# A change to a kernel

A Trainium2 kernel in Tile for eight cores. Each change is traced through the code before it is run; then its result is given, and at the end why.

## The inputs

From the reference program:

~~~python
kernel_name = 'mk_adaln_d1_jaxref_r8_30023c'
~~~

The reference program's inputs, by name, type and shape, before any split over the cores:

~~~text
L0_attn_inputs: bfloat16 [2, 1024, 512]
L0_attn_conv_w: bfloat16 [3, 512, 384]
L0_attn_conv_b: bfloat16 [384]
L0_attn_wq: bfloat16 [128, 16, 64]
L0_attn_bq: bfloat16 [16, 64]
L0_attn_wk: bfloat16 [128, 16, 64]
L0_attn_bk: bfloat16 [16, 64]
L0_attn_wv: bfloat16 [128, 16, 64]
L0_attn_bv: bfloat16 [16, 64]
L0_attn_wo: bfloat16 [16, 64, 128]
L0_attn_bo: bfloat16 [128]
L0_attn_proj_w: bfloat16 [128, 512]
L0_attn_proj_b: bfloat16 [512]
L0_ffn_base_w: bfloat16 [512, 512]
L0_ffn_base_b: bfloat16 [512]
L0_ffn_A: bfloat16 [64, 512]
L0_ffn_B: bfloat16 [16, 512, 64]
L0_ffn_router_w: bfloat16 [16, 512]
L0_c: bfloat16 [2, 512]
L0_wmod: bfloat16 [512, 3072]
~~~

## The kernel

This version passes the check below.

~~~python
import numpy as np
import concourse.bass as bass
from concourse import mybir
BF = mybir.dt.bfloat16
F32 = mybir.dt.float32
OP = mybir.AluOpType
AF = mybir.ActivationFunctionType
AX = mybir.AxisListType
NEG = -1e30
EPS = 1e-5
ALL = ("core_a", "core_b", "hbm")
def input_shard_spec():
    return {
        "L0_wmod": (None, ALL),
        "L0_ffn_B": (ALL, None, None),
        "L0_ffn_base_w": (ALL, None),
    }
def kernel(tc, ins, outs):
    nc = tc.nc
    ins = {k: v[:] for k, v in ins.items()}
    out = outs[0][:].flatten_outer_dims()
    x_d = ins["L0_attn_inputs"].flatten_outer_dims()
    with (
        tc.sbuf_pool(name="w", bufs=1) as wp,
        tc.sbuf_pool(name="a", bufs=2) as ap_,
        tc.psum_pool(name="ps", bufs=1) as pp,
        tc.tile_pool(name="dr", bufs=1, space=bass.MemoryType.DRAM) as dp,
    ):
        def W(name, shape, dt=BF):
            return wp.tile(shape, dt, name=name)
        def PS(tag, shape, dt=F32):
            return pp.tile(shape, dt, name=tag, tag=tag)
        def T(name, shape, dt=BF):
            return ap_.tile(shape, dt, name=name)
        def DR(name, shape, dt=BF):
            return dp.tile(shape, dt, name=name)
        everym = W("everym", [128, 8, 6], F32)
        everw = W("everw", [128, 8, 768])
        every = W("every", [128, 2, 8, 512])
        with tc.collective(
            replica_groups=[list(range(8))], shared_outs=[everym[:], everw[:], every[:]], sems=8
        ) as cc:
            with tc.manual_schedule(engines={mybir.EngineType.PE, mybir.EngineType.SP}):
                build(tc, nc, ins, out, x_d, W, PS, T, DR, everym, everw, every, cc)
def build(tc, nc, ins, out, x_d, W, PS, T, DR, everym, everw, every, cc):
    g = nc.gpsimd
    pe = nc.tensor
    ve = nc.vector
    ac = nc.scalar
    ac.preload_act_table_set("natural_log_exp_and_others")
    c_sb = W("c_sb", [128, 2, 4])
    ac.dma_start(out=c_sb[:], in_=ins["L0_c"].rearrange("b (p k) -> p b k", p=128))
    wm = W("wm", [128, 4, 384])
    wm_d = ins["L0_wmod"].rearrange("(p k) n -> p k n", p=128)
    ac.dma_start(out=wm[:, 0:2], in_=wm_d[:, 0:2])
    pid = nc.sync.partition_id()
    x_sb = W("x_sb", [128, 2, 512])
    for b in range(2):
        nc.sync.dma_start(out=x_sb[:, b], in_=x_d[bass.ds(pid * 256 + b * 128, 128), :])
    nc.sync.dma_start(out=wm[:, 2:4], in_=wm_d[:, 2:4])
    cw = W("cw", [128, 3, 4, 384])
    cw_d = ins["L0_attn_conv_w"].rearrange("t (k p) n -> p t k n", p=128)
    nc.sync.dma_start(out=cw[:, 1], in_=cw_d[:, 1])
    xh = W("xh", [2, 512])
    nc.sync.dma_start(out=xh[0:1, :], in_=x_d[bass.ds((pid * 256 + 2047) % 2048, 1), :])
    nc.sync.dma_start(out=xh[1:2, :], in_=x_d[bass.ds((pid * 256 + 256) % 2048, 1), :])
    tab = np.zeros((8, 8), np.float32)
    tab[:, 0:2] = 1.0
    tab[[0, 4], 0] = 0.0
    tab[[3, 7], 1] = 0.0
    for r in range(8):
        for j in range(3):
            if (3 * r + j) // 4 in (1, 4):
                tab[r, 2 + 2 * j:4 + 2 * j] = 1.0
    tab_d = nc.inline_tensor(tab.reshape(1, 64), name="core_table")
    hm = W("hm", [128, 64], F32)
    ac.dma_start(out=hm[:], in_=tab_d[0:1, :].broadcast_to([128, 64]))
    late_loads = []
    def late(**kw):
        late_loads.append(nc.sync.dma_start(**kw))
    late(out=cw[:, 2], in_=cw_d[:, 2])
    late(out=cw[:, 0], in_=cw_d[:, 0])
    wq = W("wq", [128, 1024])
    wk = W("wk", [128, 1024])
    wv = W("wv", [128, 1024])
    late(out=wq[:], in_=ins["L0_attn_wq"].rearrange("d h e -> d (h e)"))
    late(out=wk[:], in_=ins["L0_attn_wk"].rearrange("d h e -> d (h e)"))
    Bm = W("Bm", [128, 4, 2, 64])
    B_d = ins["L0_ffn_B"].rearrange("e (c p) r -> e p c r", p=128)
    for e in range(2):
        late(out=Bm[:, :, e], in_=B_d[e])
    bw = W("bw", [64, 512])
    late(out=bw[:], in_=ins["L0_ffn_base_w"])
    late(out=wv[:], in_=ins["L0_attn_wv"].rearrange("d h e -> d (h e)"))
    rows = W("rows", [36, 128])
    g.dma_start(out=rows[0:3, :], in_=ins["L0_attn_conv_b"].flatten().rearrange("(c p) -> c p", p=128))
    g.dma_start(out=rows[3:11, :], in_=ins["L0_attn_bq"].rearrange("(c h) e -> c (h e)", h=2))
    g.dma_start(out=rows[11:19, :], in_=ins["L0_attn_bk"].rearrange("(c h) e -> c (h e)", h=2))
    g.dma_start(out=rows[19:27, :], in_=ins["L0_attn_bv"].rearrange("(c h) e -> c (h e)", h=2))
    g.dma_start(out=rows[27:28, :], in_=ins["L0_attn_bo"].flatten().rearrange("(c p) -> c p", p=128))
    g.dma_start(out=rows[28:32, :], in_=ins["L0_ffn_base_b"].flatten().rearrange("(c p) -> c p", p=128))
    g.dma_start(out=rows[32:36, :], in_=ins["L0_attn_proj_b"].flatten().rearrange("(c p) -> c p", p=128))
    a2 = W("a2", [128, 512])
    late(out=a2[0:64, :], in_=ins["L0_ffn_A"])
    late(out=a2[64:128, :], in_=ins["L0_ffn_A"])
    rw = W("rw", [16, 512])
    late(out=rw[:], in_=ins["L0_ffn_router_w"])
    pw = W("pw", [128, 512])
    wo = W("wo", [128, 8, 128])
    zero = W("zero", [128, 512])
    ve.memset(zero[:], 0.0)
    def diag(name, val, base=0.0, op=OP.not_equal):
        t = W(name, [128, 128])
        ve.memset(t[:], base)
        g.affine_select(out=t[:], in_=t[:], pattern=[[-1, 128]], compare_op=op, fill=val, base=0, channel_multiplier=1)
        return t
    ident = diag("ident", 1.0)
    nident = diag("nident", -1.0)
    mq = diag("mq", NEG, op=OP.is_ge)
    vaug = [W("vaug%d" % u, [128, 8, 65]) for u in range(4)]
    for u in range(4):
        ve.memset(vaug[u][:, :, 64:65], 1.0)
    epst = W("epst", [128, 1], F32)
    ve.memset(epst[:], EPS)
    def warm(n, cols, tag="o1"):
        ps = PS(tag, [128, 512])
        for _ in range(n):
            pe.matmul(ps[:, 0:cols], zero[:, 0:128], zero[:, 0:cols], start=True, stop=True)
    warm(9, 512)
    region = tc.manual_schedule(engines={mybir.EngineType.DVE})
    region.__enter__()
    pidv = ve.partition_id()
    batch = pidv // 4
    sg = W("sg", [128, 2, 4], F32)
    ac.activation(out=sg[:], in_=c_sb[:], func=AF.Exp, scale=-1.0)
    ve.tensor_scalar(out=sg[:], in0=sg[:], scalar1=1.0, scalar2=None, op0=OP.add)
    ve.reciprocal(out=sg[:], in_=sg[:])
    sc = W("sc", [128, 2, 4])
    ve.tensor_tensor(out=sc[:], in0=sg[:], in1=c_sb[:], op=OP.mult)
    mps = PS("m0", [128, 3, 2])
    for j in range(3):
        for k in range(4):
            pe.matmul(mps[:, j, :], wm[:, k, j * 128:(j + 1) * 128], sc[:, :, k], start=(k == 0), stop=(k == 3))
    def rstd(rs, var, n):
        ac.activation(out=rs, in_=var, func=AF.Ln, bias=epst[0:n])
        ac.activation(out=rs, in_=rs, func=AF.Exp, scale=-0.5)
    def normed(dst, src, mean, rs):
        ve.tensor_scalar(out=dst, in0=src, scalar1=mean, scalar2=rs, op0=OP.subtract, op1=OP.mult)
    warm(4, 256)
    xn = W("xn", [128, 2, 512])
    mvs = []
    msg = W("msg", [128, 6], F32)
    for b in range(2):
        st = T("st", [128, 6], F32)
        mv = T("mv", [128, 2], F32)
        rs = T("rs", [128, 1], F32)
        bn = ve.bn_stats(out=st[:], in_=x_sb[:, b, :])
        if b == 1:
            ve.tensor_tensor(out=msg[:], in0=mps[:].rearrange("p j b -> p (j b)"), in1=hm[:, bass.ds(pidv * 8 + 2, 6)], op=OP.add)
            inc = cc.remote_dma_broadcast_einops(everym[:], msg[:], remote_sem=cc.sems[0], repeat="R p f -> S p R f")
            cc.wait_inc(cc.sems[0], inc, acquire=[everym[:]])
        ve.bn_aggr(out=mv[:], in_=st[:])
        rstd(rs[:], mv[:, 1:2], 128)
        mvs.append((mv, rs))
    tc.add_manual_dep(
        late_loads[0].ins, bn.ins.name,
        mybir.DependencyInfo(mybir.DependencyClass.Sync, mybir.DependencyReason.SCHED_ONLY),
        reason="keeps the DMA queues free for the modulation exchange")
    for b in range(2):
        normed(xn[:, b, :], x_sb[:, b, :], mvs[b][0][:, 0:1], mvs[b][1][:])
    xT = [[PS("s0", [128, 2, 128], BF), PS("s1", [128, 2, 128], BF)], [PS("t0", [128, 2, 128], BF), PS("t1", [128, 2, 128], BF)]]
    def xt(b, k):
        return xT[b][k // 2][:, k % 2, :]
    def x_transpose(b):
        for k in range(4):
            pe.transpose(xt(b, k), xn[:, b, k * 128:(k + 1) * 128], ident[:])
    x_transpose(0)
    ev = everym[:].rearrange("p r (j b) -> p (r j) b", b=2)
    modc = W("modc", [128, 6, 4], F32)
    ve.tensor_copy(out=modc[:].rearrange("p v k -> p (v k)"), in_=ev[:, :, bass.ds(batch, 1)].rearrange("p g o -> p (g o)"))
    hT = W("hT", [128, 4, 258])
    def modulate(b):
        for k in range(4):
            dst = hT[:, k, 1 + b * 128:129 + b * 128]
            if k < 2:
                ve.tensor_scalar(out=dst, in0=xt(b, k), scalar1=modc[:, 1, k:k + 1], scalar2=modc[:, 0, k:k + 1], op0=OP.mult, op1=OP.add)
            else:
                ac.activation(out=dst, in_=xt(b, k), func=AF.Identity, scale=modc[:, 1, k:k + 1], bias=modc[:, 0, k:k + 1])
    modulate(0)
    qkv = [W("qkv%d" % b, [128, 3, 128]) for b in range(2)]
    cps = [None, None]
    def conv(b, t, ks, tag=None):
        if tag:
            cps[b] = PS(tag, [128, 3, 128])
        for k in ks:
            for gq in range(3):
                pe.matmul(
                    cps[b][:, gq, :], cw[:, t, k, gq * 128:(gq + 1) * 128], hT[:, k, t + b * 128:t + b * 128 + 128],
                    start=bool(tag) and k == 0 and gq == 0, stop=False, skip_group_check=True)
    def conv_out(b):
        ve.tensor_tensor(out=qkv[b][:], in0=cps[b][:], in1=cols[:, 0:3].unsqueeze(2).broadcast_to([128, 3, 128]), op=OP.add)
    def ffn_weights():
        wmsg = W("wmsg", [128, 768])
        tw = PS("o1", [128, 768], BF)
        for c in range(4):
            pe.transpose(tw[:, c * 128:(c + 1) * 128], Bm[:, c].rearrange("p e r -> p (e r)"), ident[:])
        for k in range(4):
            pe.transpose(tw[:, 512 + k * 64:576 + k * 64], bw[:, k * 128:(k + 1) * 128], ident[0:64, 0:64])
        return wmsg, tw
    def ffn_weights_out(wmsg, tw):
        ve.tensor_scalar(out=wmsg[:, 0:512], in0=tw[:, 0:512], scalar1=0.5, scalar2=None, op0=OP.mult)
        ve.tensor_copy(out=wmsg[:, 512:768], in_=tw[:, 512:768])
        inc = cc.remote_dma_broadcast_einops(everw[:], wmsg[:], remote_sem=cc.sems[1], repeat="R p f -> S p R f")
        cc.wait_inc(cc.sems[1], inc, acquire=[everw[:]])
    gcol = W("gcol", [128, 4, 4])
    grow = W("grow", [128, 2, 512])
    pwg = W("pwg", [128, 512])
    gbb = grow[:, 1]
    bo2 = W("bo2", [128, 1], F32)
    AT = W("AT", [128, 4, 128])
    RT = W("RT", [128, 4, 16])
    gs = W("gs", [128, 2, 4], F32)
    ga_ = W("ga_", [128, 2, 4], F32)
    gf = W("gf", [128, 2, 4], F32)
    def gate_cols(step):
        gates = modc[:, 2:6:3, :]
        if step == 0:
            ve.tensor_scalar(out=gs[:], in0=gates, scalar1=0.0, scalar2=2.0, op0=OP.is_ge, op1=OP.mult)
        elif step == 1:
            ve.scalar_tensor_tensor(out=ga_[:], in0=gs[:], scalar=-1.0, in1=gates, op0=OP.add, op1=OP.mult)
        elif step == 2:
            ve.tensor_scalar(out=ga_[:], in0=ga_[:], scalar1=0.25, scalar2=None, op0=OP.max)
        elif step == 3:
            ve.scalar_tensor_tensor(out=gf[:], in0=gs[:], scalar=-1.0, in1=ga_[:], op0=OP.add, op1=OP.mult)
        elif step == 4:
            ve.tensor_copy(out=gcol[:, 0:2], in_=gf[:])
        else:
            ve.tensor_tensor(out=gcol[:, 2], in0=gf[:, 0], in1=cols[:, 32:36], op=OP.mult)
            ve.tensor_tensor(out=gcol[:, 3], in0=gf[:, 1], in1=cols[:, 28:32], op=OP.mult)
    def gate_rows():
        tp = PS("t0", [8, 128], BF)
        pe.transpose(tp[:], gcol[:, 0:2].rearrange("p i k -> p (i k)"), ident[:])
        r8 = W("r8", [8, 128])
        ac.copy(out=r8[:], in_=tp[:])
        rd = DR("rd", [8, 128])
        nc.sync.dma_start(out=rd[:], in_=r8[:])
        nc.sync.dma_start(
            out=grow[:], in_=rd[:].rearrange("(o i) p -> o (i p)", o=1).broadcast_to([128, 1024]).rearrange("q (i n) -> q i n", i=2))
        nc.sync.dma_start(out=pw[:], in_=ins["L0_attn_proj_w"])
        nc.sync.dma_start(out=wo[:], in_=ins["L0_attn_wo"].rearrange("h e w -> (h e) w").rearrange("(c p) w -> p c w", p=128))
    everg = W("everg", [128, 8, 768])
    def scale_ffn(part, eng=g):
        if part < 4:
            cs = slice(512 + part * 64, 576 + part * 64)
            eng.tensor_tensor(out=everg[:, :, cs], in0=everw[:, :, cs], in1=gbb.rearrange("p (j i) -> p j i", i=64), op=OP.mult)
        else:
            j = part - 4
            eng.tensor_tensor(out=everg[:, j, 0:512], in0=everw[:, j, 0:512], in1=gbb, op=OP.mult)
    def scale_proj():
        ve.tensor_tensor(out=pwg[:], in0=pw[:], in1=grow[:, 0], op=OP.mult)
    def prep_bo():
        ps = PS("m0", [128, 1])
        for c in range(8):
            pe.matmul(ps[:], wo[:, c, :], colb[:, 19 + c:20 + c], start=(c == 0), stop=(c == 7))
        ve.tensor_tensor(out=bo2[:], in0=ps[:], in1=cols[:, 27:28], op=OP.add)
    def prep_router(tag):
        tp = PS(tag, [128, 4, 144], BF)
        for k in range(4):
            pe.transpose(tp[:, k, 0:128], a2[:, k * 128:(k + 1) * 128], ident[:])
        for k in range(4):
            pe.transpose(tp[:, k, 128:144], rw[:, k * 128:(k + 1) * 128], ident[0:16, 0:16])
        return tp
    def prep_router_out(tp):
        ac.copy(out=AT[:], in_=tp[:, :, 0:128])
        ac.copy(out=RT[:], in_=tp[:, :, 128:144])
    qh = [W("qh%d" % u, [128, 4, 128]) for u in range(4)]
    kh = [W("kh%d" % u, [128, 4, 128]) for u in range(4)]
    units = [(b, hf) for b in range(2) for hf in range(2)]
    hps, vps = {}, {}
    def heads(u, tagk, tagq):
        b, hf = units[u]
        for w, src, tag in ((wk, 1, tagk), (wq, 0, tagq)):
            ps = hps[u, src] = PS(tag, [128, 4, 128])
            for i in range(4):
                c = 4 * hf + i
                pe.matmul(ps[:, i, :], w[:, c * 128:(c + 1) * 128], qkv[b][:, src, :], start=True, stop=True)
    def k_out(u):
        hf = units[u][1]
        for i in range(4):
            ac.activation(out=kh[u][:, i, :], in_=hps[u, 1][:, i, :], func=AF.Identity, bias=cols[:, 11 + 4 * hf + i:12 + 4 * hf + i])
    def q_out(u):
        hf = units[u][1]
        bias = cols[:, 3 + 4 * hf:7 + 4 * hf]
        ve.tensor_tensor(out=qh[u][:], in0=hps[u, 0][:], in1=bias.unsqueeze(2).broadcast_to([128, 4, 128]), op=OP.add)
    def v_heads(u, tag):
        b, hf = units[u]
        ps = vps[u] = PS(tag, [128, 512])
        pe.matmul(ps[:], qkv[b][:, 2, :], wv[:, hf * 512:(hf + 1) * 512], start=True, stop=True)
    def v_out(u):
        if u == 0:
            ve.tensor_copy(out=vaug[u][:, :, 0:64], in_=vps[u][:].rearrange("p (h e) -> p h e", e=64))
        else:
            ac.copy(out=vaug[u][:, :, 0:64], in_=vps[u][:].rearrange("p (h e) -> p h e", e=64))
    OT = [W("OT%d" % u, [128, 4, 128]) for u in range(4)]
    sps, tps, ms, pbs, ops = {}, {}, {}, {}, {}
    def mask_s(u):
        sps[u] = [PS("s%d" % par, [128, 4, 128]) for par in range(2)]
        for par in range(2):
            pe.matmul(sps[u][par][:], ident[:], mq[:].unsqueeze(1).broadcast_to([128, 4, 128]), start=True, stop=False, skip_group_check=True)
    def qk_s(u):
        for i in range(4):
            for par in range(2):
                r = slice(par * 64, par * 64 + 64)
                pe.matmul(sps[u][par][:, i, :], qh[u][r, i, :], kh[u][r, i, :], start=False, stop=True, skip_group_check=True)
    def max_s(u):
        ms[u] = [T("m%d" % par, [128, 4]) for par in range(2)]
        for par in range(2):
            ve.tensor_reduce(out=ms[u][par][:], in_=sps[u][par][:], op=OP.max, axis=AX.X)
    def qk_t(u):
        tps[u] = [PS("t%d" % par, [128, 4, 128]) for par in range(2)]
        for i in range(4):
            for par in range(2):
                r = slice(par * 64, par * 64 + 64)
                pe.matmul(tps[u][par][:, i, :], kh[u][r, i, :], qh[u][r, i, :], start=(i == 0), stop=False, skip_group_check=True)
    def sub_max(u):
        pbs[u] = [T("p%d" % par, [128, 4, 128]) for par in range(2)]
        for par in range(2):
            t, p = tps[u][par], pbs[u][par]
            for i in range(4):
                pe.matmul(t[:, i, :], ms[u][par][:, i:i + 1].broadcast_to([128, 128]), nident[:], start=False, stop=True, skip_group_check=True)
            ac.activation(out=p[:], in_=t[:], func=AF.Exp, scale=0.125)
    def select(u):
        for par in range(2):
            p = pbs[u][par]
            g.affine_select(out=p[:], in_=p[:], pattern=[[0, 4], [1, 128]], compare_op=OP.is_ge, fill=0.0, base=0, channel_multiplier=-1)
    def pv(u):
        tag = "ooot"[u]
        banks = [PS(tag + "%d" % par, [128, 512]) for par in range(2)]
        ov = [o[:, 0:260].rearrange("p (i e) -> p i e", e=65) for o in banks]
        ops[u] = T("o_sb", [128, 4, 2, 64]), ov, [o[:, 264:512] for o in banks]
        for par in range(2):
            for i in range(4):
                pe.matmul(ov[par][:, i, :], pbs[u][par][:, i, :], vaug[u][:, 2 * i + par, :], start=True, stop=True)
    def pv_out(u):
        o_sb, o = ops[u][:2]
        rc = [T("rc%d" % par, [128, 4, 1], F32) for par in range(2)]
        for par in range(2):
            ve.reciprocal(out=rc[par][:], in_=o[par][:, :, 64:65])
        for par in range(2):
            ve.tensor_tensor(out=o_sb[:, :, par, :], in0=o[par][:, :, 0:64], in1=rc[par][:].broadcast_to([128, 4, 64]), op=OP.mult)
    def o_t(u, tag="m0"):
        tp = ops[u, "T"] = PS(tag, [128, 4, 128], BF)
        for i in range(4):
            pe.transpose(tp[:, i, :], ops[u][0][:, i].rearrange("p a e -> p (a e)"), ident[:])
    def o_t_out(u):
        ac.copy(out=OT[u][:], in_=ops[u, "T"][:])
    out_sb = [[W("out_sb%d%d" % (b, n), [128, 256]) for n in range(2)] for b in range(2)]
    F = [dict(), dict()]
    def f_x(b):
        F[b]["x1"] = [PS("so"[b] + "%d" % n, [128, 256]) for n in range(2)]
        for n in range(2):
            x1 = F[b]["x1"][n]
            pe.matmul(x1[:], ident[:], x_sb[:, b, n * 256:(n + 1) * 256], start=True, stop=False, skip_group_check=True)
            for k in range(2):
                pe.matmul(
                    x1[:, k * 128:(k + 1) * 128], gcol[:, 2, 2 * n + k:2 * n + k + 1].broadcast_to([128, 128]), ident[:],
                    start=False, stop=False, skip_group_check=True)
    def f_wo(b, hf):
        if hf == 0:
            wps = PS("m1", [128, 512])
            F[b]["wo"] = wps[:, 0:128]
            spare["wo%d" % b] = wps[:, 264:512]
        for c in range(4 * hf, 4 * hf + 4):
            pe.matmul(F[b]["wo"], wo[:, c, :], OT[2 * b + hf][:, c % 4, :], start=(c == 0), stop=(c == 7))
    def f_wo_out(b):
        oT = F[b]["oT"] = T("oT", [128, 128])
        ac.activation(out=oT[:], in_=F[b]["wo"], func=AF.Identity, bias=bo2[:])
    def f_x1(b):
        for n in range(2):
            pe.matmul(F[b]["x1"][n][:], F[b]["oT"][:], pwg[:, n * 256:(n + 1) * 256], start=False, stop=True, skip_group_check=True)
    def f_stats(b):
        st = T("st2", [128, 2, 6], F32)
        for n in range(2):
            ve.bn_stats(out=st[:, n], in_=F[b]["x1"][n][:])
        mv2 = F[b]["mv"] = T("mv2", [128, 2], F32)
        ve.bn_aggr(out=mv2[:], in_=st[:])
    def f_rstd(b):
        rs = F[b]["rs"] = T("rs2", [128, 1], F32)
        rstd(rs[:], F[b]["mv"][:, 1:2], 128)
    def f_xn(b):
        xn2 = F[b]["xn2"] = [T("xn2%d" % n, [128, 256]) for n in range(2)]
        nm = T("nm", [128, 1], F32)
        ve.scalar_tensor_tensor(out=nm[:], in0=F[b]["mv"][:, 0:1], scalar=-1.0, in1=F[b]["rs"][:], op0=OP.mult, op1=OP.mult)
        ac.activation(out=xn2[1][:], in_=F[b]["x1"][1][:], func=AF.Identity, scale=F[b]["rs"][:], bias=nm[:])
        normed(xn2[0][:], F[b]["x1"][0][:], F[b]["mv"][:, 0:1], F[b]["rs"][:])
    def f_h2(b):
        tp = F[b]["h2T"] = [PS("t%d" % kk, [128, 2, 128], BF) for kk in range(2)]
        for k in range(4):
            pe.transpose(tp[k // 2][:, k % 2, :], F[b]["xn2"][k // 2][:, k % 2 * 128:(k % 2 + 1) * 128], ident[:])
    def f_h2_out(b):
        tp = F[b]["h2T"]
        h2 = F[b]["h2"] = T("h2", [128, 4, 128])
        for k in (0, 2, 1, 3):
            src = tp[k // 2][:, k % 2, :]
            if k < 2:
                ve.tensor_scalar(out=h2[:, k, :], in0=src, scalar1=modc[:, 4, k:k + 1], scalar2=modc[:, 3, k:k + 1], op0=OP.mult, op1=OP.add)
            else:
                ac.activation(out=h2[:, k, :], in_=src, func=AF.Identity, scale=modc[:, 4, k:k + 1], bias=modc[:, 3, k:k + 1])
    def f_router(b):
        h2 = F[b]["h2"]
        ps = PS(("m0", "t1")[b], [128, 512])
        spare["rt%d" % b] = ps[:, 264:512]
        lg, rp = F[b]["lg"], F[b]["rp"] = ps[:, 0:16], ps[:, 16:144]
        for k in (0, 2, 1, 3):
            pe.matmul(lg, h2[:, k, :], RT[:, k, :], start=(k == 0), stop=(k == 3), skip_group_check=True)
        for k in (0, 2, 1, 3):
            pe.matmul(rp, AT[:, k, :], h2[:, k, :], start=False, stop=(k == 3), skip_group_check=True)
    def f_top(b):
        top = F[b]["top"] = T("top", [128, 8], F32)
        ve.max(out=top[:], in_=F[b]["lg"])
        k1 = F[b]["k1"] = T("k1", [128, 16], F32)
        ve.tensor_scalar(out=k1[:], in0=F[b]["lg"], scalar1=top[:, 1:2], scalar2=None, op0=OP.is_ge)
        ngm = F[b]["ngm"] = T("ngm", [128, 1], F32)
        ve.tensor_scalar(out=ngm[:], in0=top[:, 0:1], scalar1=-1.0, scalar2=None, op0=OP.mult)
    def f_exp(b):
        ex = F[b]["ex"] = T("ex", [128, 16], F32)
        ac.activation(out=ex[:], in_=F[b]["lg"], func=AF.Exp, bias=F[b]["ngm"][:])
    def f_res(b):
        resT = F[b]["resT"] = T("resT", [128, 128])
        ac.copy(out=resT[:], in_=F[b]["rp"])
    def f_norm(b):
        dn = F[b]["dn"] = T("dn", [128, 1], F32)
        we = T("we", [128, 16], F32)
        ve.scalar_tensor_tensor(out=we[:], in0=F[b]["k1"][:], scalar=1e-6, in1=F[b]["ex"][:], op0=OP.add, op1=OP.mult, accum_out=dn[:])
        ve.reciprocal(out=dn[:], in_=dn[:])
    def f_combine(b):
        cmb = F[b]["cmb"] = T("cmb", [128, 16])
        ve.scalar_tensor_tensor(out=cmb[:], in0=F[b]["ex"][:], scalar=F[b]["dn"][:], in1=F[b]["k1"][:], op0=OP.mult, op1=OP.mult)
    spare = {}
    def fill(name, count):
        for _ in range(count):
            pe.matmul(spare[name], zero[:, 0:128], zero[:, 0:248], start=True, stop=True, skip_group_check=True)
    def f_base(b, n):
        x1 = F[b]["x1"][n]
        for k in range(2):
            c = 2 * n + k
            pe.matmul(x1[:, k * 128:(k + 1) * 128], gcol[:, 3, c:c + 1].broadcast_to([128, 128]), ident[:], start=False, stop=False, skip_group_check=True)
        for k in range(4):
            pe.matmul(
                x1[:], F[b]["h2"][:, k, :], everg[:, 4 * n:4 * n + 4, 512 + k * 64:576 + k * 64],
                start=False, stop=False, skip_group_check=True)
    def f_gate(b):
        F[b]["cp"] = [PS("m%d" % hf, [128, 4, 128]) for hf in range(2)]
        for hf in range(2):
            for jj in range(4):
                for i in range(2):
                    e = 8 * hf + 2 * jj + i
                    pe.matmul(F[b]["cp"][hf][64 * i:64 * i + 64, jj, :], F[b]["cmb"][:, e:e + 1].broadcast_to([128, 64]), ident[:], start=True, stop=True)
    def f_gate_out(b):
        for hf in range(2):
            F[b]["G", hf] = T("G%d" % hf, [128, 4, 128])
        rb = F[b]["resT"][:].unsqueeze(1).broadcast_to([128, 4, 128])
        cs = T("cs", [128, 4, 128])
        for q in range(2):
            ve.tensor_tensor(out=F[b]["G", 0][:, 2 * q:2 * q + 2], in0=F[b]["cp"][0][:, 2 * q:2 * q + 2], in1=rb[:, 2 * q:2 * q + 2], op=OP.mult)
        ac.copy(out=cs[:], in_=F[b]["cp"][1][:])
        ve.tensor_tensor(out=F[b]["G", 1][:], in0=cs[:], in1=rb, op=OP.mult)
    def f_y(b, n):
        cs = slice(n * 256, (n + 1) * 256)
        for j in range(8):
            pe.matmul(
                F[b]["x1"][n][:], F[b]["G", j // 4][:, j % 4, :], everg[:, j, cs],
                start=False, stop=(j == 7), skip_group_check=True)
    def f_out(b, n):
        src = F[b]["x1"][n][:]
        if n == 0:
            ve.tensor_copy(out=out_sb[b][n][:], in_=src)
        else:
            ac.copy(out=out_sb[b][n][:], in_=src)
    x_transpose(1)
    conv(0, 1, (0, 2, 1, 3), "m0")
    modulate(1)
    xnh = W("xnh", [2, 512])
    sth = W("sth", [2, 6], F32)
    mvh = W("mvh", [2, 2], F32)
    rsh = W("rsh", [2, 1], F32)
    ve.bn_stats(out=sth[:], in_=xh[:])
    ve.bn_aggr(out=mvh[:], in_=sth[:])
    rstd(rsh[:], mvh[:, 1:2], 2)
    normed(xnh[:], xh[:], mvh[:, 0:1], rsh[:])
    conv(1, 1, (0, 2, 1, 3), "o1")
    conv(0, 2, range(4))
    conv(1, 0, (0, 1))
    tph = PS("m1", [128, 4, 2], BF)
    for k in range(4):
        pe.transpose(tph[:, k, :], xnh[:, k * 128:(k + 1) * 128], ident[0:2, 0:2])
    tpb = PS("o0", [128, 36], BF)
    pe.transpose(tpb[:], rows[:], ident[0:36, 0:36])
    conv(1, 0, (2, 3))
    th = W("th", [128, 4, 2], F32)
    gate_cols(0)
    ve.tensor_tensor(out=th[:], in0=tph[:], in1=modc[:, 1].unsqueeze(2).broadcast_to([128, 4, 2]), op=OP.mult)
    gate_cols(1)
    ve.tensor_tensor(out=th[:], in0=th[:], in1=modc[:, 0].unsqueeze(2).broadcast_to([128, 4, 2]), op=OP.add)
    gate_cols(2)
    ve.tensor_tensor(out=hT[:, :, 0:258:257], in0=th[:], in1=hm[:, bass.ds(pidv * 8, 2)].unsqueeze(1).broadcast_to([128, 4, 2]), op=OP.mult)
    gate_cols(3)
    cols = W("cols", [128, 36], F32)
    ve.tensor_copy(out=cols[:], in_=tpb[:])
    gate_cols(4)
    gate_cols(5)
    conv(0, 0, range(4))
    gate_rows()
    conv_out(0)
    colb = W("colb", [128, 36])
    conv(1, 2, range(4))
    heads(0, "m1", "t1")
    conv_out(1)
    q_out(0)
    fw = ffn_weights()
    ffn_weights_out(*fw)
    region.__exit__(None, None, None)
    with tc.manual_schedule(engines={mybir.EngineType.DVE, mybir.EngineType.Activation, mybir.EngineType.Pool}):
        k_out(0)
        mask_s(0)
        qk_s(0)
        max_s(0)
        heads(1, "m1", "m0")
        k_out(1)
        q_out(1)
        qk_t(0)
        v_heads(0, "o1")
        v_out(0)
        rt = prep_router("o0")
        sub_max(0)
        select(0)
        prep_router_out(rt)
        mask_s(1)
        qk_s(1)
        max_s(1)
        heads(2, "m0", "m1")
        qk_t(1)
        v_heads(1, "o1")
        k_out(2)
        q_out(2)
        v_out(1)
        sub_max(1)
        select(1)
        scale_ffn(0)
        scale_ffn(1)
        pv(0)
        pv_out(0)
        mask_s(2)
        qk_s(2)
        max_s(2)
        o_t(0, "o0")
        o_t_out(0)
        heads(3, "m1", "m0")
        k_out(3)
        qk_t(2)
        pv(1)
        q_out(3)
        sub_max(2)
        select(2)
        scale_ffn(2)
        mask_s(3)
        pv_out(1)
        qk_s(3)
        max_s(3)
        v_heads(2, "m0")
        v_heads(3, "m1")
        v_out(2)
        v_out(3)
        o_t(1, "o1")
        o_t_out(1)
        qk_t(3)
        ve.tensor_copy(out=colb[:], in_=cols[:])
        scale_proj()
        scale_ffn(4, ve)
        scale_ffn(5, ve)
        sub_max(3)
        select(3)
        for part in (3, 7, 8, 9, 10, 11):
            scale_ffn(part)
        prep_bo()
        pv(2)
        f_wo(0, 0)
        pv_out(2)
        f_wo(0, 1)
        f_wo_out(0)
        f_x(0)
        scale_ffn(6, ve)
        f_x1(0)
        f_stats(0)
        pv(3)
        spare["t0"] = ops[3][2][0]
        pv_out(3)
        o_t(2, "m0")
        f_x(1)
        o_t_out(2)
        f_wo(1, 0)
        f_rstd(0)
        o_t(3, "m0")
        f_xn(0)
        o_t_out(3)
        fill("t0", 5)
        f_wo(1, 1)
        f_wo_out(1)
        fill("t0", 4)
        f_h2(0)
        f_h2_out(0)
        f_x1(1)
        f_stats(1)
        fill("wo1", 4)
        f_router(0)
        f_rstd(1)
        f_top(0)
        f_exp(0)
        f_xn(1)
        f_res(0)
        f_base(0, 0)
        f_norm(0)
        f_combine(0)
        f_base(0, 1)
        f_h2(1)
        f_gate(0)
        f_h2_out(1)
        f_gate_out(0)
        f_router(1)
        f_top(1)
        f_exp(1)
        f_res(1)
        f_y(0, 0)
        f_norm(1)
        f_combine(1)
        f_out(0, 0)
        f_y(0, 1)
        f_gate(1)
        f_out(0, 1)
        f_gate_out(1)
        f_base(1, 0)
        f_y(1, 0)
        f_out(1, 0)
        f_base(1, 1)
        f_y(1, 1)
        f_out(1, 1)
    pieces = []
    for b in range(2):
        parts = b + 1
        for n in range(2):
            for q in range(parts):
                pieces.append((b, slice(n * 256, (n + 1) * 256), n, slice(q * (128 // parts), (q + 1) * (128 // parts)), cc.sems[2 + len(pieces)]))
    outv = out.rearrange("(r b p) d -> b p r d", r=8, b=2)
    for arm in tc.SwitchCoreId([mybir.EngineType.Pool, mybir.EngineType.SP], n=128):
        if arm.logical % 8 != 0:
            for b, cs, n, pr, sem in pieces:
                cc.remote_dma_broadcast_einops(every[pr, b, :, cs], out_sb[b][n][pr, :], remote_sem=sem, repeat="R p f -> S p R f")
            for b, cs, n, pr, sem in pieces:
                cc.wait_inc(sem, 14, acquire=[every[pr, b, :, cs]])
        else:
            for b, cs, n, pr, sem in pieces:
                if pr.start == 0:
                    nc.sync.dma_start(out=out[b * 128:(b + 1) * 128, cs], in_=out_sb[b][n][:])
                cc.wait_inc(sem, 14, acquire=[every[pr, b, :, cs]])
                nc.sync.dma_start(out=outv[b][pr, 1:8, cs], in_=every[pr, b, 1:8, cs])
~~~

## The check

Each version is built for the chip and then run in the instruction-level simulator with its race detector on. The run must end, and the outputs must be finite and agree with the reference within bounds. A version can fail by a data race, a semaphore race, a deadlock, NaN or inf, wrong values, a read of memory that it has not written, or a refusal by the build. The simulator fills memory that was never written with NaN and refuses most reads of bytes that still belong to an earlier tile. Tile gives a tile its slot at its first write; tiles of one tag take their slots in the order in which the code first writes them, while other ready work may be reordered; a deadlock over slots is found when the kernel is built.

## Change 1, to the kernel above

~~~diff
--- before.py
+++ after.py
@@ -109,14 +109,17 @@
     wo = W("wo", [128, 8, 128])
     zero = W("zero", [128, 512])
     ve.memset(zero[:], 0.0)
-    def diag(name, val, base=0.0, op=OP.not_equal):
+    def diag(name, val, base=0.0, op=OP.not_equal, at=0):
         t = W(name, [128, 128])
         ve.memset(t[:], base)
-        g.affine_select(out=t[:], in_=t[:], pattern=[[-1, 128]], compare_op=op, fill=val, base=0, channel_multiplier=1)
+        g.affine_select(out=t[:], in_=t[:], pattern=[[-1, 128]], compare_op=op, fill=val, base=at, channel_multiplier=1)
         return t
     ident = diag("ident", 1.0)
     nident = diag("nident", -1.0)
     mq = diag("mq", NEG, op=OP.is_ge)
+    mqx = diag("mqx", NEG, op=OP.is_ge, at=-64)
+    swap = diag("swap", 1.0, at=64)
+    g.affine_select(out=swap[:], in_=swap[:], pattern=[[-1, 128]], compare_op=OP.not_equal, fill=1.0, base=-64, channel_multiplier=1)
     vaug = [W("vaug%d" % u, [128, 8, 65]) for u in range(4)]
     for u in range(4):
         ve.memset(vaug[u][:, :, 64:65], 1.0)
@@ -201,15 +204,15 @@
         ve.tensor_tensor(out=qkv[b][:], in0=cps[b][:], in1=cols[:, 0:3].unsqueeze(2).broadcast_to([128, 3, 128]), op=OP.add)
     def ffn_weights():
         wmsg = W("wmsg", [128, 768])
-        tw = PS("o1", [128, 768], BF)
+        tw = PS("o0", [128, 768], BF)
         for c in range(4):
             pe.transpose(tw[:, c * 128:(c + 1) * 128], Bm[:, c].rearrange("p e r -> p (e r)"), ident[:])
         for k in range(4):
             pe.transpose(tw[:, 512 + k * 64:576 + k * 64], bw[:, k * 128:(k + 1) * 128], ident[0:64, 0:64])
         return wmsg, tw
     def ffn_weights_out(wmsg, tw):
-        ve.tensor_scalar(out=wmsg[:, 0:512], in0=tw[:, 0:512], scalar1=0.5, scalar2=None, op0=OP.mult)
-        ve.tensor_copy(out=wmsg[:, 512:768], in_=tw[:, 512:768])
+        ac.activation(out=wmsg[:, 0:512], in_=tw[:, 0:512], func=AF.Copy, scale=0.5)
+        ac.copy(out=wmsg[:, 512:768], in_=tw[:, 512:768])
         inc = cc.remote_dma_broadcast_einops(everw[:], wmsg[:], remote_sem=cc.sems[1], repeat="R p f -> S p R f")
         cc.wait_inc(cc.sems[1], inc, acquire=[everw[:]])
     gcol = W("gcol", [128, 4, 4])
@@ -259,7 +262,7 @@
     def scale_proj():
         ve.tensor_tensor(out=pwg[:], in0=pw[:], in1=grow[:, 0], op=OP.mult)
     def prep_bo():
-        ps = PS("m0", [128, 1])
+        ps = PS("s0", [128, 1])
         for c in range(8):
             pe.matmul(ps[:], wo[:, c, :], colb[:, 19 + c:20 + c], start=(c == 0), stop=(c == 7))
         ve.tensor_tensor(out=bo2[:], in0=ps[:], in1=cols[:, 27:28], op=OP.add)
@@ -285,9 +288,7 @@
                 c = 4 * hf + i
                 pe.matmul(ps[:, i, :], w[:, c * 128:(c + 1) * 128], qkv[b][:, src, :], start=True, stop=True)
     def k_out(u):
-        hf = units[u][1]
-        for i in range(4):
-            ac.activation(out=kh[u][:, i, :], in_=hps[u, 1][:, i, :], func=AF.Identity, bias=cols[:, 11 + 4 * hf + i:12 + 4 * hf + i])
+        ac.copy(out=kh[u][:], in_=hps[u, 1][:])
     def q_out(u):
         hf = units[u][1]
         bias = cols[:, 3 + 4 * hf:7 + 4 * hf]
@@ -297,16 +298,16 @@
         ps = vps[u] = PS(tag, [128, 512])
         pe.matmul(ps[:], qkv[b][:, 2, :], wv[:, hf * 512:(hf + 1) * 512], start=True, stop=True)
     def v_out(u):
-        if u == 0:
-            ve.tensor_copy(out=vaug[u][:, :, 0:64], in_=vps[u][:].rearrange("p (h e) -> p h e", e=64))
-        else:
-            ac.copy(out=vaug[u][:, :, 0:64], in_=vps[u][:].rearrange("p (h e) -> p h e", e=64))
+        ac.copy(out=vaug[u][:, :, 0:64], in_=vps[u][:].rearrange("p (h e) -> p h e", e=64))
     OT = [W("OT%d" % u, [128, 4, 128]) for u in range(4)]
     sps, tps, ms, pbs, ops = {}, {}, {}, {}, {}
     def mask_s(u):
         sps[u] = [PS("s%d" % par, [128, 4, 128]) for par in range(2)]
-        for par in range(2):
-            pe.matmul(sps[u][par][:], ident[:], mq[:].unsqueeze(1).broadcast_to([128, 4, 128]), start=True, stop=False, skip_group_check=True)
+        lo, hi = slice(0, 64), slice(64, 128)
+        for par, r, sel, m in ((0, lo, ident, mq), (1, hi, swap, mqx)):
+            pe.matmul(sps[u][par][:], sel[r, :], m[r, :].unsqueeze(1).broadcast_to([64, 4, 128]), start=True, stop=False, skip_group_check=True)
+        for par, r, sel, m in ((0, hi, ident, mq[hi, 64:128]), (1, lo, swap, mq[lo, 0:64])):
+            pe.matmul(sps[u][par][:, :, 64:128], sel[r, :], m.unsqueeze(1).broadcast_to([64, 4, 64]), start=False, stop=False, skip_group_check=True)
     def qk_s(u):
         for i in range(4):
             for par in range(2):
@@ -324,11 +325,14 @@
                 pe.matmul(tps[u][par][:, i, :], kh[u][r, i, :], qh[u][r, i, :], start=(i == 0), stop=False, skip_group_check=True)
     def sub_max(u):
         pbs[u] = [T("p%d" % par, [128, 4, 128]) for par in range(2)]
+        for i in range(4):
+            for par, hf in ((0, 0), (1, 1), (0, 1), (1, 0)):
+                r = slice(hf * 64, hf * 64 + 64)
+                pe.matmul(
+                    tps[u][par][:, i, r], ms[u][par][r, i:i + 1].broadcast_to([64, 128]), nident[r, r],
+                    start=False, stop=True, skip_group_check=True)
         for par in range(2):
-            t, p = tps[u][par], pbs[u][par]
-            for i in range(4):
-                pe.matmul(t[:, i, :], ms[u][par][:, i:i + 1].broadcast_to([128, 128]), nident[:], start=False, stop=True, skip_group_check=True)
-            ac.activation(out=p[:], in_=t[:], func=AF.Exp, scale=0.125)
+            ac.activation(out=pbs[u][par][:], in_=tps[u][par][:], func=AF.Exp, scale=0.125)
     def select(u):
         for par in range(2):
             p = pbs[u][par]
@@ -517,131 +521,130 @@
     heads(0, "m1", "t1")
     conv_out(1)
     q_out(0)
-    fw = ffn_weights()
-    ffn_weights_out(*fw)
     region.__exit__(None, None, None)
     with tc.manual_schedule(engines={mybir.EngineType.DVE, mybir.EngineType.Activation, mybir.EngineType.Pool}):
         k_out(0)
+        fw = ffn_weights()
+        ffn_weights_out(*fw)
         mask_s(0)
         qk_s(0)
         max_s(0)
+        qk_t(0)
         heads(1, "m1", "m0")
         k_out(1)
         q_out(1)
-        qk_t(0)
         v_heads(0, "o1")
         v_out(0)
-        rt = prep_router("o0")
+        v_heads(1, "o0")
         sub_max(0)
         select(0)
-        prep_router_out(rt)
+        v_out(1)
         mask_s(1)
         qk_s(1)
         max_s(1)
-        heads(2, "m0", "m1")
-        qk_t(1)
-        v_heads(1, "o1")
+        heads(2, "m1", "m0")
         k_out(2)
         q_out(2)
-        v_out(1)
+        v_heads(2, "o0")
+        qk_t(1)
         sub_max(1)
         select(1)
         scale_ffn(0)
-        scale_ffn(1)
-        pv(0)
-        pv_out(0)
+        v_out(2)
         mask_s(2)
         qk_s(2)
         max_s(2)
-        o_t(0, "o0")
-        o_t_out(0)
         heads(3, "m1", "m0")
         k_out(3)
+        q_out(3)
+        pv(0)
+        pv_out(0)
         qk_t(2)
-        pv(1)
-        q_out(3)
         sub_max(2)
         select(2)
-        scale_ffn(2)
+        scale_ffn(1)
         mask_s(3)
-        pv_out(1)
         qk_s(3)
         max_s(3)
-        v_heads(2, "m0")
         v_heads(3, "m1")
-        v_out(2)
         v_out(3)
-        o_t(1, "o1")
-        o_t_out(1)
+        o_t(0)
+        o_t_out(0)
+        pv(1)
+        pv_out(1)
+        ac.copy(out=colb[:], in_=cols[:])
+        rt = prep_router("m1")
+        prep_router_out(rt)
         qk_t(3)
-        ve.tensor_copy(out=colb[:], in_=cols[:])
+        sub_max(3)
+        select(3)
+        for part in (2, 3, 7, 8, 9, 10, 11):
+            scale_ffn(part)
+        prep_bo()
+        f_wo(0, 0)
         scale_proj()
         scale_ffn(4, ve)
+        o_t(1)
+        o_t_out(1)
+        pv(2)
+        pv_out(2)
         scale_ffn(5, ve)
-        sub_max(3)
-        select(3)
-        for part in (3, 7, 8, 9, 10, 11):
-            scale_ffn(part)
-        prep_bo()
-        pv(2)
-        f_wo(0, 0)
-        pv_out(2)
+        f_x(0)
         f_wo(0, 1)
         f_wo_out(0)
-        f_x(0)
-        scale_ffn(6, ve)
         f_x1(0)
-        f_stats(0)
         pv(3)
         spare["t0"] = ops[3][2][0]
         pv_out(3)
-        o_t(2, "m0")
+        o_t(2)
         f_x(1)
         o_t_out(2)
         f_wo(1, 0)
+        f_stats(0)
+        o_t(3)
+        o_t_out(3)
         f_rstd(0)
-        o_t(3, "m0")
-        f_xn(0)
-        o_t_out(3)
         fill("t0", 5)
         f_wo(1, 1)
         f_wo_out(1)
-        fill("t0", 4)
+        f_xn(0)
+        fill("t0", 2)
+        f_x1(1)
+        f_stats(1)
         f_h2(0)
         f_h2_out(0)
-        f_x1(1)
-        f_stats(1)
+        scale_ffn(6, ve)
+        f_rstd(1)
         fill("wo1", 4)
         f_router(0)
-        f_rstd(1)
         f_top(0)
+        f_xn(1)
         f_exp(0)
-        f_xn(1)
         f_res(0)
         f_base(0, 0)
         f_norm(0)
         f_combine(0)
+        f_h2(1)
         f_base(0, 1)
-        f_h2(1)
+        f_h2_out(1)
         f_gate(0)
-        f_h2_out(1)
         f_gate_out(0)
         f_router(1)
         f_top(1)
         f_exp(1)
         f_res(1)
         f_y(0, 0)
+        f_out(0, 0)
         f_norm(1)
         f_combine(1)
-        f_out(0, 0)
         f_y(0, 1)
         f_gate(1)
         f_out(0, 1)
         f_gate_out(1)
         f_base(1, 0)
+        f_base(1, 1)
         f_y(1, 0)
         f_out(1, 0)
-        f_base(1, 1)
         f_y(1, 1)
         f_out(1, 1)
     pieces = []
~~~

### Trace

1. Hunks in diff order.
 - `diag` gains `at`. New SBUF tiles `mqx` and `swap` ([128,128] bf16) appear, with a second Pool select on `swap`.
 - `ffn_weights` moves from PSUM tag o1 to o0, and its evacuation moves from DVE to ACT.
 - `prep_bo` moves from m0 to s0.
 - `k_out` becomes one ACT copy without bias.
 - `v_out` is always on ACT.
 - `mask_s` becomes four 64-row matmuls into s0/s1.
 - `sub_max` becomes sixteen 64-row matmuls into t0/t1, followed by the two exps.
 - The main sequence is reordered: `ffn_weights` enters the ACT/Pool region, and tags change for `heads(2)`, `v_heads`, `prep_router` and `o_t`.

2. New masks. `mq` keeps 0 where p-j>=0, so it is NEG at j>p. `mqx` uses p-j-64>=0, so it is NEG at j>p-64. `swap` with `at=64` fills 1 at j=p+64, and the second select with `base=-64` fills 1 at j=p-64. The second select works in place on the first one's output. The Trainium skill's GPSIMD page warns that consecutive Pool instructions are no barrier between cores, but each lane here reads its own partition and Tile adds the dependency. The growth is 512 B per partition.

3. `mask_s`, s0. The first matmul uses `ident[0:64,:]` with `mq[0:64,:]`: rows q<64 get mq[q,j], rows q>=64 get 0, over all 512 columns, with start=True. The second uses ident hi with `mq[hi,64:128]` into columns 64:128 of each head and adds mq[q,j] to rows q>=64. For those rows j<64 is never masked, so the bank holds exactly mq.

4. `mask_s`, s1. The first matmul uses `swap[hi]` with `mqx[hi]`: row q<64 takes mqx[q+64,j], NEG at j>q. The second uses `swap[lo]` with `mq[lo,0:64]`: row q>=64, column 64+j' takes mq[q-64,j'], NEG where 64+j'>q. This is the same causal mask. Shapes are K=64, M=128, moving [64,4,128] and [64,4,64], and both operands of each matmul start at the same partition. The first write set every written-bit of the bank, so later start=False writes add.

5. `sub_max`. Output `tps[u][par][:, i, r]` is [128 keys, 64 queries]. The stationary operand is `ms[r,i]` broadcast to [64,128] and the moving one is `nident[r,r]`, so each column q gets -m[q]. The pairs (0,0),(1,1),(0,1),(1,0) cover both halves of both banks once per i. The first `qk_t` write in each bank starts the group, and every column was written before the subtraction.

6. Do two row tiles meet in one bank? They do now: s0 is written from rows 0-63 and then from rows 64-127, and s1, t0 and t1 likewise. The Trainium skill's PSUM page says different row tiles may not access one bank at the same time, and Tile gives two PE writes only queue order. With i=0 in `sub_max`: A is t0/row 0, B is t1/row 64, C is t0/row 64, D is t1/row 0. C shares its row group with B, so it cannot stream while B does. B was issued after A with equal length (N=64), and the TensorE page states that matmuls start and end in program order. So C streams after A has streamed. D starts no earlier than C, hence after B. The next i begins t0/row 0, sharing rows with D, which follows C.

7. The same test on `mask_s`. s0/row 0 and s1/row 64 both have N=512; s0/row 64 shares rows with the second. s1/row 0 follows in order with N=256. `qk_s` begins s0/row 0, behind s1/row 0, so after s0/row 64; then s1/row 64 starts after that. No adjacent pair shares a bank across row tiles. This is ordering through the array alone; no semaphore supports it, and a checker that demands one could object. It remains the main open risk.

8. Dropped `bk`. A score gains q·bk, constant over keys for one query, and both orientations drop it alike. Softmax cancels it, and the maximum still comes from the same scores. The values are unchanged apart from rounding.

9. `ffn_weights`. tw is 1536 B, one bank. o0 last held `tpb`, read by the `cols` copy earlier. ACT reads 0:512 with scale 0.5 and 512:768 by copy, so everw has the same contents. In Pool order the send precedes the wait on `cc.sems[1]`, and every core sends before it waits. No wait of the earlier form is lost.

10. Slots, one per tag.
 - m1: heads(0) k, heads(1), heads(2), heads(3), v_heads(3), prep_router, f_wo(0), f_wo(1), f_gate. Each reader (`k_out`, `v_out(3)`, `prep_router_out`, `f_wo_out`) stands before the next first write.
 - m0: heads q for 1, 2, 3, then o_t(0), (1), (2), (3), f_router(0), f_gate. `q_out`, `o_t_out` and `f_res(0)` precede each successor.
 - o0: tpb, tw, v_heads(1), v_heads(2), pv(0), pv(1), pv(2), f_x(1). `v_out(2)` precedes pv(0).
 - o1: conv, v_heads(0), pv(0) onward, likewise in order.
 - s0: sps(3), prep_bo, f_x(0). `max_s(3)` and the bo2 add stand before.
 - t0/t1: qk_t(3), pv(3), f_h2(0). The `fill("t0",...)` calls all come before `f_h2(0)`.

11. SBUF rotation with bufs=2. `pbs[2]` is written by `sub_max(2)`, and pv(0), the last reader of `pbs[0]`, precedes it. `pbs[3]` needs pv(1), which precedes `sub_max(3)`. `o_sb` of pv(2) needs o_t(0), which came earlier. `ms[2]` needs `sub_max(0)`. No backward cycle appears.

12. Moved reads. `prep_bo` reads colb, which ACT writes before prep_router. `f_wo(0,0)` reads OT[0], written after o_t(0); `f_wo(0,1)` follows `o_t_out(1)`. everg parts 0, 1, 2, 3, 7-11 are on Pool and 4, 5, 6 on DVE; all twelve precede `f_base` and `f_y` in the code, and Tile orders the engines. `scale_ffn(6, ve)` stands ahead of `f_y(0, 0)`. `f_stats(0)` after `f_x1(0)` and `f_xn(0)` after `f_rstd(0)` both hold.

13. Weighing. Values, slots and reads close. The riskiest new access is the pair of row tiles in one PSUM bank; the interleave `for par, hf in ((0, 0), (1, 1), (0, 1), (1, 0))` separates same-bank writes by a matmul on the later one's row group. The forecast is a pass, with a bank conflict as the likeliest failure.

Verdict before the run: it passes the check (chance of passing: 66 in 100).

### Result

The version failed with a data race.

~~~text
concourse.bass_interp.WorkerRaceCondition: Worker process crashed during simulation: 1 (exit code 1), 2 (exit code 1), 3 (exit code 1), 4 (exit code 1), 5 (exit code 1), 6 (exit code 1), 7 (exit code 1), 8 (exit code 1)
Worker 1 raised bass_rust.PsumBankConflict: PSUM bank conflict (core 0): PE WRITE(s0_453) and the earlier PE WRITE(s0_453) both use PSUM bank 2, partitions 0-31, and nothing orders them: the earlier instruction is PE instruction #256 and engine PE is only synchronized with PE instructions through #196. PSUM collision: two Tensor Engine matmuls from different row tiles (stationary operands at SBUF partitions 0 and 64, tiling mode 64x128) write the same PSUM bank quadrant (partitions 0-127 and 0-127) without ordering. The PE array runs different row tiles of one tiling mode concurrently; on trn2 [cut]
Prior Instruction I-455 :  PE Matmult wait:S[Pool_88]>=3 out=[dt.float32@s0_453_set:[[512, 128], [1, 512]]] in=[dt.bfloat16@mq_171_set:[[128, 64], [0, 4], [1, 128]], dt.bfloat16@ident_161_set:[[128, 64], [1, 128]]] start_tensor_calc=True stop_tensor_calc=False tile_size=(64, 128) tile_position=(0, 0) ldweights=False  layer=timed_kernel
Current Instruction I-457 :  PE Matmult out=[dt.float32@s0_453_set+64:[[512, 128], [128, 4], [1, 64]]] in=[dt.bfloat16@mq_171_set+8256:[[128, 64], [0, 4], [1, 64]], dt.bfloat16@ident_161_set+8192:[[128, 64], [1, 128]]] start_tensor_calc=False stop_tensor_calc=False tile_size=(64, 128) tile_position=(64, 0) ldweights=False  layer=timed_kernel
Prior Instruction Traceback:
File "kernel.py", line 44, in kernel
build(tc, nc, ins, out, x_d, W, PS, T, DR, everym, everw, every, cc)
File "kernel.py", line 529, in build
mask_s(0)
File "kernel.py", line 308, in mask_s
pe.matmul(sps[u][par][:], sel[r, :], m[r, :].unsqueeze(1).broadca
~~~

## Trying a fix

Steps 6 and 7 already found this: I-455 and I-457 are `mask_s(0)`'s row tiles (0, 0) and (64, 0) in `s0_453`. Array order is no semaphore; each bank needs one 64-row position. `sub_max` repeats the slip in t0/t1, so its crossing half needs all 128 rows.

~~~diff
--- before.py
+++ after.py
@@ -307,5 +307,5 @@
         for par, r, sel, m in ((0, lo, ident, mq), (1, hi, swap, mqx)):
             pe.matmul(sps[u][par][:], sel[r, :], m[r, :].unsqueeze(1).broadcast_to([64, 4, 128]), start=True, stop=False, skip_group_check=True)
-        for par, r, sel, m in ((0, hi, ident, mq[hi, 64:128]), (1, lo, swap, mq[lo, 0:64])):
+        for par, r, sel, m in ((0, lo, swap, mq[lo, 0:64]), (1, hi, ident, mq[hi, 64:128])):
             pe.matmul(sps[u][par][:, :, 64:128], sel[r, :], m.unsqueeze(1).broadcast_to([64, 4, 64]), start=False, stop=False, skip_group_check=True)
     def qk_s(u):
@@ -329,6 +329,7 @@
             for par, hf in ((0, 0), (1, 1), (0, 1), (1, 0)):
                 r = slice(hf * 64, hf * 64 + 64)
+                kr = r if hf == par else slice(0, 128)
                 pe.matmul(
-                    tps[u][par][:, i, r], ms[u][par][r, i:i + 1].broadcast_to([64, 128]), nident[r, r],
+                    tps[u][par][:, i, r], ms[u][par][kr, i:i + 1].broadcast_to([kr.stop - kr.start, 128]), nident[kr, r],
                     start=False, stop=True, skip_group_check=True)
         for par in range(2):
~~~

Banks s0 and t0 now see only row position 0 or full-height matmuls, s1 and t1 only position 64 or full-height ones. `swap[lo]` with `mq[lo, 0:64]` fills the same lower-right triangle in s0, `ident[hi]` does so in s1, and zeros of `nident` add nothing. Mixing 64-row and 128-row matmuls in one bank already passed in the kernel. The remaining risk is a fault elsewhere in the reordered sequence, which the first conflict hid; the slot walk shows none. Chance of passing: 86 in 100.

The patched version passed the check.

The pass confirms the cause at `mask_s`; the reported pair is gone because each score bank keeps one 64-row position. This cures the fault, though the patched version was not run on a chip. The `sub_max` hunk was not tested alone; it takes back the 64-row split for the crossing halves only. "each bank needs one 64-row position" is too strict: two positions with a semaphore-backed wait between them are also allowed.

## Why change 1 failed

The deciding rule is in the message and in the Trainium skill's PSUM page: different row tiles may not write one bank at once, and software must synchronize them. Before the change, `mask_s` and `sub_max` used full 128-row matmuls, and `qk_s` and `qk_t` kept each bank on one row position.

A chip can be harmed: that page measured error 1004 or silently wrong sums. Whether this pair overlaps on silicon is not run.

The trace in hindsight. Steps 6 and 7 found the place and closed it wrongly. Step 7 says "No adjacent pair shares a bank across row tiles", and step 6 that C "streams after A has streamed". The line of step 7 is true of adjacent matmuls, but adjacency is not what the rule asks about. Both steps build an order out of matmuls starting and ending in program order plus a matmul standing between. Step 6 had itself stated the ban on simultaneous access and that Tile gives only queue order, and then argued past them. Start and end order permits overlap, and the message asks for synchronization, not adjacency.

Step 7's line that "no semaphore supports it" was the finding, yet step 13 forecast a pass. `sub_max` had the same mixing, `((0, 0), (1, 1), (0, 1), (1, 0))`, into t0 and t1; that this pair would also be reported is likely, not run. The patched version has neither mixing.

Step 13 also misdescribes its own interleave. It says same-bank writes are separated "by a matmul on the later one's row group", but between B (t1/row 64) and D (t1/row 0) stands only C, which is on row 64.

Step 9 has a false step that did not decide the run. It places a wait behind the send in Pool order, but `cc.wait_inc` as called here executes nothing and holds no engine. It declares the count, and this core's later accesses of `everw` wait for it.

To carry over. When a matmul is split along its contraction rows, list the stationary start partition of every write to each PSUM bank; two different row tiles of one tiling mode in one bank and quadrant need an order backed by a wait or an explicit drain, which queue order or an interleaved matmul does not give.
